# A change to a kernel

A Trainium2 kernel in raw Bass. Each change is traced through the code before it is run; then its result is given, and at the end why.

## The inputs

The reference program's inputs, by name, type and shape:

~~~text
x: float32 [4, 1024, 256]
ctx_1024: float32 [4, 77, 256]
mask_BxS2_bk0: bool [4, 77]
L0_attn_wq: float32 [1024, 256]
L0_attn_wk: float32 [1024, 256]
L0_attn_wv: float32 [1024, 256]
L0_attn_wo: float32 [256, 1024]
L0_xattn_Wq: float32 [256, 256]
L0_xattn_bq: float32 [256]
L0_xattn_Wkv: float32 [256, 512]
L0_xattn_bkv: float32 [512]
L0_xattn_Wo: float32 [256, 256]
L0_xattn_bo: float32 [256]
L0_ffn_w_red: float32 [256, 16]
L0_ffn_wg: float32 [8, 16]
L0_ffn_W1: float32 [8, 256, 512]
L0_ffn_b1: float32 [8, 512]
L0_ffn_W2: float32 [8, 512, 256]
L0_ffn_b2: float32 [8, 256]
L1_attn_W_qkv: float32 [256, 192]
L1_attn_b_qkv: float32 [192]
L1_attn_W_out: float32 [64, 256]
L1_attn_b_out: float32 [256]
L1_xattn_in_proj_weight: float32 [256, 768]
L1_xattn_in_proj_bias: float32 [768]
L1_xattn_out_proj_weight: float32 [256, 256]
L1_xattn_out_proj_bias: float32 [256]
L1_ffn_w_r: float32 [256, 1]
L1_ffn_b_r: float32 [1]
L1_ffn_W1: float32 [256, 1024]
L1_ffn_b1: float32 [1024]
L1_ffn_W2: float32 [1024, 256]
L1_ffn_b2: float32 [256]
~~~

## The kernel

This version passes the check below. Parts that the changes do not touch are left out, as marked.

~~~python
from contextlib import ExitStack
import concourse.bass as bass
from concourse import mybir
F32 = mybir.dt.float32
F32R = mybir.dt.float32r
BF16 = mybir.dt.bfloat16
I32 = mybir.dt.int32
ALU = mybir.AluOpType
ACT = mybir.ActivationFunctionType
AX = mybir.AxisListType
P = 128
D = 256
# ... lines 13 to 15 left out
        self.sems = sems
        self.count = {}
# ... lines 18 to 20 left out
    def inc(self, name, n=1):
        self.count[name] = self.count.get(name, 0) + n
    def at(self, name, back=0):
        value = self.count.get(name, 0) - back
        if self.reg is not None and self.per.get(name, 0):
            assert value > 0 or self.mute, name
            return self.reg * self.per[name] + value
        return value
# ... lines 29 to 34 left out
        self.count = dict(start)
# ... lines 36 to 39 left out
        self.count = {k: start.get(k, 0) + trips * n for k, n in per.items()}
class Writer(Tally):
    def __init__(self, nc, eng, role, sems, weights=0):
        super().__init__(sems)
        self.nc, self.eng, self.role = nc, eng, role
        self.weights = weights
    def on(self, role):
        return self.role == role and not self.mute
    def wait(self, name, value):
        if isinstance(value, int) and value <= 0:
            return
        self.eng.wait_ge(self.sems[name], value)
    def waits(self, *pairs):
        pairs = [(name, value if isinstance(value, int) else self.eng.to_reg(value)) for name, value in pairs]
        if not all(isinstance(value, int) for _, value in pairs):
            self.eng.wait_ge(self.sems["w"], self.weights)
        for name, value in pairs:
            self.wait(name, value)
    def fixed(self, value):
        return value if isinstance(value, int) else self.eng.snap(value)
# ... lines 60 to 65 left out
class Room:
    def __init__(self, nc, ctx, tag):
        self.nc, self.ctx, self.tag = nc, ctx, tag
        self.sems = []
# ... lines 70 to 73 left out
    def sb(self, name, shape, dt=F32):
        return self.ctx.enter_context(self.nc.sbuf_tensor(f"{self.tag}_{name}", shape, dt))
    def ps(self, name, shape, dt=F32):
        return self.ctx.enter_context(self.nc.psum_tensor(f"{self.tag}_{name}", shape, dt))
    def sem(self, name):
        self.sems.append(self.nc.alloc_semaphore(name=f"{self.tag}_{name}"))
        return self.sems[-1]
class Choice(Room):
    def __init__(self, nc, ctx, X, B, w_r, b_r, W1, b1, W2, b2):
        super().__init__(nc, ctx, "h")
        NT = X.shape[1]
# ... lines 85 to 87 left out
        self.w_r, self.b_r, self.W1, self.b1, self.W2, self.b2 = w_r, b_r, W1, b1, W2, b2
# ... lines 89 to 100 left out
        self.rows = self.sb("rows", [P, 2, S])
# ... lines 102 to 106 left out
        self.before = self.sb("before", [P, TB + 1])
# ... lines 108 to 112 left out
        self.at = self.sb("at", [P, NT], I32)
        self.xc = self.sb("xc", [P, 2, self.KEEP // P, D])
        self.bk = self.sb("bk", [P, NT], I32)
        self.weights = nc.dram_tensor("weights_scratch", (B, S), F32, kind="Internal").ap()
        self.apart = [nc.dram_tensor(f"chosen_in{b}", (S, D), F32, kind="Internal").ap() for b in range(B)]
        names = ["cst", "wr", "w", "pr", "wd", "col", "cnt", "selb", "sel", "pd", "at", "bk"]
        names += [f"{n}{b}" for n in ("out", "rows", "sc", "x") for b in range(B)]
        self.s = {n: self.sem(n) for n in names}
# ... lines 121 to 126 left out
        eng.affine_select(out=self.trib[:, :], in_=self.trib[:, :], compare_op=ALU.is_ge, fill=0.0, base=-1,
                          pattern=[[1, P]], channel_multiplier=-1).then_inc(self.s["cst"], 1)
        eng.tensor_copy(self.li[:, :], self.place[:, :]).then_inc(self.s["cst"], 1)
# ... lines 130 to 136 left out
    def weigh(self, w, b, k):
# ... lines 138 to 140 left out
        if w.on("vector"):
# ... lines 142 to 144 left out
            w.eng.tensor_tensor(self.prod[:, :, :], self.X[:, t:t + 2, :], self.wrow[:, :].unsqueeze(1).to_broadcast([P, 2, D]),
                                ALU.mult).then_inc(self.s["pr"], 1)
            w.eng.wait_ge(self.s["pr"], n + 1)
# ... lines 148 to 158 left out
    def read(self, w, b):
        if w.on("sync"):
# ... lines 161 to 163 left out
            w.eng.dma_start(self.rows[:, b % 2, :], self.weights[b, :].partition_broadcast(P)).then_inc(self.s[f"rows{b}"], 16)
    def count(self, w, b, t):
        n = b * self.TB + t
        if w.on("vector"):
            w.eng.wait_ge(self.s["col"], b + 1)
            w.eng.wait_ge(self.s[f"rows{b}"], 16)
# ... lines 170 to 184 left out
    def rank(self, w, b, ps):
        TB = self.TB
        w.eng.wait_ge(self.s["selb"], b + 1)
        w.eng.matmul(ps[:, 0:TB + 1], self.trib[:, :], self.selb[:, b, :], start=True, stop=False)
        for t in range(TB):
            last = w.eng.matmul(ps[:, t + 1:TB + 1], self.onesb[:, :], self.selb[:, b, t:t + 1].to_broadcast([P, TB - t]),
                                start=False, stop=t == TB - 1)
        return last
    def places(self, w, b):
        TB, k = self.TB, 5 * b
        cols = slice(b * TB, (b + 1) * TB)
        if w.on("vector"):
            w.eng.scalar_tensor_tensor(out=self.u[:, :], in0=self.li[:, :], scalar=self.before[:, TB:TB + 1],
                                       in1=self.before[:, 0:TB], op0=ALU.add, op1=ALU.subtract).then_inc(self.s["pd"], 1)
            w.eng.wait_ge(self.s["pd"], k + 1)
            w.eng.tensor_tensor(self.d0[:, :], self.before[:, 0:TB], self.u[:, :], ALU.subtract).then_inc(self.s["pd"], 1)
# ... lines 201 to 205 left out
            w.eng.tensor_copy(self.at[:, cols], self.dest[:, :]).then_inc(self.s["at"], 1)
# ... lines 207 to 211 left out
    def scatter(self, w, b, t):
        if w.on("gpsimd"):
            n = b * self.TB + t
            w.eng.wait_ge(self.s["at"], b + 1)
            w.eng.indirect_dma_start(self.apart[b], bass.IndirectOffsetOnAxis(ap=self.at[:, n:n + 1], axis=0), self.X[:, n, :], None)\
# ... lines 217 to 222 left out
def make_identity(pool, tile, sem):
    pool.memset(tile[:, :], 0.0).then_inc(sem, 1)
    pool.wait_ge(sem, 1)
    pool.affine_select(out=tile[:, :], in_=tile[:, :], compare_op=ALU.not_equal, fill=1.0, base=0,
                       pattern=[[-1, P]], channel_multiplier=1).then_inc(sem, 1)
def layer0_self_attention(nc, x, wqT, wkT, wvT, woT, y):
    TOK = x.shape[0]
    HD = 64
    SEG = wqT.shape[1] // HD
    ROWS = SEG * HD
    GH = 4
    GT = GH * HD
    NG = TOK // GT
    KC = ROWS // P
# ... lines 237 to 247 stand in the diff
        xs = m.sb("xs", [P, 2, D])
# ... lines 249 to 255 stand in the diff
        kA = m.sb("kA", [P, 2, ROWS], F32R)
        kB = m.sb("kB", [P, 2, ROWS], F32R)
        vd = m.sb("vd", [P, 2, KC, HD])
        pr = m.sb("pr", [P, RING, ROWS])
        total = m.sb("total", [P, 2, ROWS])
        nmax = m.sb("nmax", [P, 2, KC])
        nT = m.sb("nT", [KC, 2, P])
        rowmask = m.sb("rowmask", [KC, KC, P], mybir.dt.bfloat16)
        oU = m.sb("oU", [P, 512])
        turned = m.sb("turned", [P, 512])
        rec = m.sb("rec", [P, 512])
        inv = m.sb("inv", [P, 512 // 32])
        oT = m.sb("oT", [P, 2, KC, P])
        res = m.sb("res", [P, 2, D])
        bst = m.sb("bst", [P, 2, 6])
        mv = m.sb("mv", [P, 2, 2])
        rstd = m.sb("rstd", [P, 2, 4])
        zero = m.sb("zero", [P, 1])
        mhalf = m.sb("mhalf", [P, 1])
        eps = m.sb("eps", [P, 1])
        idle = m.sb("idle", [1, 1])
        psS = m.ps("psS", [P, 2, 2, 512])
# ... lines 278 to 284 stand in the diff
        def task_list():
            slots = dict(zip(PLACES, QK, strict=True))
            slots[0, "3d"] = slots[2, "3b"] = ("O",)
            slots[2, "3"] = ("T",)
            for n, place in enumerate(((0, "k6"), (1, "k1"), (2, "k6"), (2, "k7"))):
# ... lines 290 to 297 stand in the diff
                row, slot = w.fixed(g % NG * GT), w.fixed(g % XB)
                w.waits(("var", w.at("var")), ("mi", w.at("mi")))
                w.eng.dma_start(xg[:, bass.ds(slot, 1), :, :],
                                x[bass.ds(row, GT), :].rearrange("(t p) c -> p t c", p=P)).then_inc(sems["x"], 16)
# ... lines 302 to 313 stand in the diff
                w.wait("md", w.at("md", back[0]))
                w.wait("ma", w.at("ma", back[1]))
                if kind == "T":
                    w.wait("x", w.at("x"))
                    for cc in range(2):
                        for tt in range(2):
# ... lines 320 to 335 stand in the diff
                            last = w.eng.matmul(ps[:, :], xp[:, cc, tt * P:(tt + 1) * P], wp[:, cc, c2 * 512:(c2 + 1) * 512],
                                                start=n == 0 and cc == 0, stop=n == 2 and cc == 1)
                elif kind == "S":
                    w.wait("ad", w.at("ad", 3 if more else 0))
                    for q in range(2):
                        last = w.eng.matmul(ps[q * HD:(q + 1) * HD, :], ones[:, :], total[:, buf, q * 512:(q + 1) * 512],
                                            start=True, stop=True)
                elif kind == "O":
                    w.wait("w", 16)
                    w.wait("ot", w.at("ot"))
                    for c in range(KC):
                        last = w.eng.matmul(ps[:, 0:D], oT[:, buf, c, :], wo[:, c, :], start=c == 0, stop=c == KC - 1)
                last.then_inc(sems["mi"], 1)
            w.inc("mi")
            if kind == "T":
                if w.on("scalar"):
                    w.wait("mi", w.at("mi"))
                    w.wait("xl", w.at("xl"))
                    w.eng.activation(xT[:, :, :].rearrange("p a b -> p (a b)"), ps[:, :], ACT.Copy).then_inc(sems["ma"], 1)
                    w.eng.activation(xh[:, :, :].rearrange("p a b -> p (a b)"), ps[:, :], ACT.Copy).then_inc(sems["ma"], 1)
                if w.on("vector"):
                    w.wait("ma", w.at("ma", -2))
                    w.eng.tensor_tensor(xl[:, :, :].rearrange("p a b -> p (a b)"), xT[:, :, :].rearrange("p a b -> p (a b)"),
                                        xh[:, :, :].rearrange("p a b -> p (a b)").bitcast(F32), ALU.subtract).then_inc(sems["xl"], 1)
# ... lines 360 to 382 stand in the diff
                    w.wait("bv", w.at("bv"))
                    w.wait("mi", w.at("mi"))
                    w.eng.activation(vg[:, tt, c2 * 512:(c2 + 1) * 512], ps[:, :], ACT.Copy).then_inc(sems["ma"], 1)
            elif kind == "S":
                if w.on("vector"):
                    w.wait("mi", w.at("mi"))
                    w.eng.transpose(turned[:, :], ps[:, :]).then_inc(sems["md"], 1)
            elif kind == "O":
                if w.on("vector"):
                    w.wait("mi", w.at("mi"))
                    w.wait("yo", w.at("yo"))
                    xr = xg[:, bass.ds(G % XB, 1), buf, :].rearrange("p a c -> p (a c)")
                    w.eng.tensor_tensor(res[:, buf, :], ps[:, 0:D], xr, ALU.add).then_inc(sems["md"], 1)
            w.inc("ma" if kind in "TV" else "md")
        def moments(w, buf):
            if w.on("vector"):
                w.wait("md", w.at("md"))
                w.link(w.eng.bn_stats(bst[:, buf, :], res[:, buf, :]), "dv")
                w.eng.memset(idle[:, :], 0.0)
                w.eng.bn_aggr(mv[:, buf, :], bst[:, buf, :]).then_inc(sems["var"], 1)
# ... lines 403 to 405 left out
        def root(w, buf):
            if w.on("gpsimd"):
                w.wait("y", w.at("y"))
                w.wait("var", w.at("var"))
                w.link(w.eng.tensor_tensor(rstd[:, buf, 0:1], mv[:, buf, 1:2], eps[:, :], ALU.add), "pl")
                w.link(w.eng.tensor_tensor(rstd[:, buf, 1:2], rstd[:, buf, 0:1], mhalf[:, :], ALU.pow), "pl")
                w.link(w.eng.tensor_tensor(rstd[:, buf, 2:3], mv[:, buf, 0:1], rstd[:, buf, 1:2], ALU.mult), "pl")
                w.eng.tensor_tensor(rstd[:, buf, 3:4], zero[:, :], rstd[:, buf, 2:3], ALU.subtract).then_inc(sems["rstd"], 1)
            else:
                w.inc("pl", 3)
            w.inc("rstd")
        def norm_out(w, G, buf):
            if w.on("scalar"):
                w.wait("rstd", w.at("rstd"))
                w.eng.activation(res[:, buf, :], res[:, buf, :], ACT.Identity, bias=rstd[:, buf, 3:4],
                                 scale=rstd[:, buf, 1:2]).then_inc(sems["y"], 1)
            w.inc("y")
            if w.on("sync"):
                row = w.fixed(G * GT + buf * P)
# ... lines 425 to 441 stand in the diff
                tt, half = j // 2, j % 2
                for c2 in range(2):
                    w.eng.dma_start(vd[c2 * HD:(c2 + 1) * HD, b, :, :],
                                    vg[half * HD:(half + 1) * HD, tt, c2 * 512:(c2 + 1) * 512]
                                    .rearrange("p (k d) -> p k d", d=HD)).then_inc(sems["bv"], 16)
            w.inc("bv", 2 * 16)
        def largest(w, i, b, back=None):
            u, half = i // 2, i % 2
            if w.on("tensor"):
                if i == 0:
                    w.wait(f"a{b}", w.at(f"a{b}"))
                    w.wait("mn", w.at("mn"))
                if back is not None:
                    w.wait("md", w.at("md", back))
                w.wait("mxr", w.at("mxr", 1))
                w.eng.matmul(psX[:, half, :], qA[:, b, u * P:(u + 1) * P], kA[:, b, half * 512:(half + 1) * 512],
                             start=True, stop=True).then_inc(sems["mx"], 1)
            w.inc("mx")
            if w.on("vector"):
                w.wait("mx", w.at("mx"))
                w.eng.tensor_reduce(nmax[:, half, u:u + 1], psX[:, half, :], AX.X, ALU.max, negate=True)\
                    .then_inc(sems["mxr"], 1)
            w.inc("mxr")
        def max_rows(w, b):
            if w.on("tensor"):
                w.wait("mxr", w.at("mxr"))
                for half in range(2):
                    last = w.eng.transpose(psX[0:KC, 0, half * P:(half + 1) * P], nmax[:, half, :], ident[:, :])
                last.then_inc(sems["mt"], 1)
            w.inc("mt")
            if w.on("vector"):
                w.wait("mt", w.at("mt"))
                w.link(w.eng.tensor_copy(nT[:, 0, :], psX[0:KC, 0, 0:P]), "dv")
                w.eng.tensor_tensor(nT[:, 1, :], nT[:, 0, :], psX[0:KC, 0, P:2 * P], ALU.min).then_inc(sems["mn"], 1)
            else:
                w.inc("dv")
            w.inc("mn")
        def masked(w, b):
            if w.on("vector"):
                w.wait("mn", w.at("mn"))
                w.eng.tensor_tensor(qB[0:KC, b, :].rearrange("p (u q) -> p u q", q=P),
                                    nT[:, 1, :].unsqueeze(1).to_broadcast([KC, KC, P]), rowmask[:, :, :], ALU.mult)\
                    .then_inc(sems["mb"], 1)
            w.inc("mb")
        def scores(w, kc, b, a):
            half = kc % 2
            if w.on("tensor"):
# ... lines 489 to 492 left out
                elif kc == 0:
                    w.wait("mb", w.at("mb"))
                kt, qt = (kB, qB) if a else (kA, qA)
                for q in range(2):
                    last = w.eng.matmul(psS[:, half, q, :], kt[:, b, kc * P:(kc + 1) * P], qt[:, b, q * 512:(q + 1) * 512],
# ... lines 498 to 503 left out
            n = w.count.get("e", 0) % RING
            if w.on("scalar"):
                w.wait("s", w.at("s"))
                w.wait("pv", w.at("pv", {0: 3, 1: 2}.get(kc, 1 - kc % 2)))
# ... lines 508 to 511 left out
        def add_up(w, kc, buf):
# ... lines 513 to 515 left out
            if w.on("gpsimd"):
# ... lines 517 to 522 left out
                w.eng.tensor_tensor(total[:, buf, :], first, pr[:, n, :], ALU.add).then_inc(sems["ad"], 1)
            w.inc("ad")
        def values(w, kc, b):
            n = w.count.get("pv", 0) % RING
            if w.on("tensor"):
                if kc == 0:
                    w.wait("bv", w.at("bv"))
                    w.wait("nm", w.at("nm"))
                w.wait("e", w.at("pv", -1))
                for q in range(2):
                    last = w.eng.matmul(psO[q * HD:(q + 1) * HD, :], vd[:, b, kc, :], pr[:, n, q * 512:(q + 1) * 512],
# ... lines 534 to 536 left out
        def take_out(w):
            if w.on("scalar"):
                w.wait("pv", w.at("pv"))
                w.wait("ot", w.at("ot"))
                w.eng.activation(oU[:, :], psO[:, :], ACT.Copy).then_inc(sems["nm"], 1)
            w.inc("nm")
        def turn_back(w):
            if w.on("vector"):
                w.wait("md", w.at("md"))
# ... lines 546 to 559 left out
        def group(w, G, first=False, left=2):
            last = left == 0
            for j in range(GH):
                more = not (last and j == GH - 1)
                b, nb = j % 2, (j + 1) % 2
                old = not (first and j == 0)
                def step(i):
                    if not more:
                        return
                    before = (j - 1) % GH
                    back = None
                    if (i == 0 and (before, "3c") in SLOTS) or (i == 1 and (before, "3c") not in SLOTS):
                        back = int((before, "3d") in SLOTS and not (first and j == 1))
                    if i == 13 and (j, "2b") in SLOTS:
                        back = 0
                    largest(w, i, nb, back)
                def piece(where, bank=None, under=(0, 0)):
                    task = SLOTS.get((j, where))
                    ahead = 2 if task == ("T",) or j == 3 else 1
                    if task is None or (not old if task[0] == "O" else ahead > left):
                        return under
                    if task[0] == "O":
                        misc(w, task, G - (j == 0), 1 if j == 0 else 0, bank=bank, back=under)
                    else:
                        misc(w, task, G + ahead, (G + ahead) % 2, bank=bank, back=under)
                    return under[0] + int(task[0] in "QKO"), under[1] + {"T": 2, "V": 1}.get(task[0], 0)
                for p in range(KC // 2):
                    for kc in (2 * p, 2 * p + 1):
                        scores(w, kc, b, 0)
                        step(2 * kc)
                        scores(w, kc, b, 1)
                        add_up(w, kc, j % 2)
                        outs = j % 2 == 1 and not (first and j == 1)
                        if outs and kc == 2:
                            root(w, 1 if j == 1 else 0)
# ... lines 595 to 601 stand in the diff
                        piece(f"k{kc}")
                        if old and kc == 4:
                            turn_back(w)
                        if old and kc == 5:
                            divide(w, (j - 1) % GH)
                    if p == 1:
                        piece("1")
                    if p in (1, 2):
                        values(w, 2 * p - 2, b)
                        values(w, 2 * p - 1, b)
                        if p == 1 and old:
                            misc(w, ("S",), G, (j + 1) % 2)
                        if p == 1 and more:
                            build_v(w, (j + 1) % GH, nb)
                    if p == 2:
                        under = piece("2")
                        if w.on("tensor") and (j, "2b") in SLOTS:
                            w.wait("mxr", w.at("mxr"))
                        piece("2b", bank=psX[:, 1, :], under=under)
# ... lines 621 to 623 left out
                if more:
                    max_rows(w, nb)
                rest_first = left > 0 and SLOTS.get((j, "3"), ("T",))[0] in "QK"
                if more and not rest_first:
                    masked(w, nb)
                first_d, first_a = under = piece("3")
                if more and rest_first:
                    masked(w, nb)
                under = piece("3b", bank=psX[:, 1, :], under=under)
                if w.on("tensor") and (j, "3c") in SLOTS:
                    w.wait("mn", w.at("mn"))
                under = piece("3c", bank=psX[:, 0, :], under=under)
                piece("3d", under=(under[0] - first_d, under[1] - first_a))
                if j == 1 and not last:
                    load_x(w, G + 2)
        def walk(w):
            banks = [psS[:, i // 2, i % 2, :] for i in range(4)] + [psX[:, i, :] for i in range(2)] + [psM[:, :]]
# ... lines 641 to 656 stand in the diff
                for c2 in range(2):
                    misc(w, ("V", tt, c2), 0, 0, bank=banks[2 * tt + c2], back=(0, 2 * tt + c2))
            build_v(w, 0, 0)
            if w.role == "tensor":
                w.wait("md", w.at("md"))
            ahead = [t for t, place in zip(QK, PLACES, strict=True) if place[0] == 3]
            for i in range(2 * KC):
                largest(w, i, 0)
                if i == 3:
# ... lines 666 to 673 stand in the diff
                w.wait("md", w.at("md"))
            group(w, 0, first=True)
            w.loop(w.eng, NG - 3, lambda i: group(w, i + 1))
            group(w, NG - 2, left=1)
            group(w, NG - 1, left=0)
            misc(w, ("S",), NG - 1, 1, more=False)
            turn_back(w)
            divide(w, GH - 1)
            misc(w, ("O",), NG - 1, 1)
            moments(w, 1)
            root(w, 1)
            norm_out(w, NG - 1, 1)
            return w
        @block.sync
        def _(eng):
            w = walk(Writer(nc, eng, "sync", sems, weights=16))
# ... lines 690 to 692 left out
            make_identity(eng, ident, sems["cst"])
            eng.memset(mhalf[:, :], -0.5).then_inc(sems["cst"], 1)
            eng.memset(eps[:, :], EPS).then_inc(sems["cst"], 1)
            eng.memset(zero[:, :], 0.0).then_inc(sems["cst"], 1)
            eng.memset(rowmask[:, :, :], 0.0).then_inc(sems["cst"], 1)
            eng.wait_ge(sems["cst"], 6)
            eng.affine_select(out=rowmask[:, :, :], in_=rowmask[:, :, :], compare_op=ALU.not_equal, fill=1.0, base=0,
                              pattern=[[-1, KC], [0, P]], channel_multiplier=1).then_inc(sems["cst"], 1)
            eng.wait_ge(sems["cst"], 7)
            walk(Writer(nc, eng, "gpsimd", sems))
        @block.vector
        def _(eng):
            eng.memset(ones[:, :], 1.0).then_inc(sems["cstv"], 1)
            eng.memset(qB[0:HD, :, :].bitcast(F32), 0.0).then_inc(sems["cstv"], 1)
            eng.memset(kB[0:HD, :, :].bitcast(F32), 0.0).then_inc(sems["cstv"], 1)
            eng.wait_ge(sems["cstv"], 3)
            eng.memset(kB[0:KC, :, :].bitcast(F32), 1.0).then_inc(sems["cstv"], 1)
            eng.wait_ge(sems["cst"], 7)
# ... lines 711 to 718 stand in the diff
            walk(Writer(nc, eng, "scalar", sems))
        @block.tensor
        def _(eng):
            eng.wait_ge(sems["cst"], 2)
            eng.wait_ge(sems["cstv"], 4)
            walk(Writer(nc, eng, "tensor", sems))
def cross_attention(nc, tag, X, y, kv, w_q, b_q, w_k, b_k, w_v, b_v, w_o, b_o, mask, hall=None):
    B, TK, _ = kv.shape
    NT = X.shape[1]
    H, HD, R, NQ = 16, 16, 32, 4
    BT = 512
# ... lines 730 to 733 left out
    RB = 3
    NS = 16 * (4 if mask is not None else 3)
    K4 = NQ * TK
    with ExitStack() as ctx:
        m = Room(nc, ctx, tag)
        wq, wk = (m.sb(n, [P, 2, NQ * P]) for n in ("wq", "wk"))
        wv, wo = (m.sb(n, [P, 2, D]) for n in ("wv", "wo"))
        bq, bk = (m.sb(n, [P, NQ]) for n in ("bq", "bk"))
        bqs, bks = (m.sb(n, [P, NQ]) for n in ("bqs", "bks"))
        bv = m.sb("bv", [P, D])
# ... lines 744 to 750 left out
        mb = m.sb("mb", [TK, B])
# ... lines 752 to 754 left out
        xT = m.sb("xT", [P, 2, BT])
# ... lines 756 to 759 left out
        E = m.sb("E", [TK, 2, NQ, BT])
# ... lines 761 to 773 left out
        psS = m.ps("psS", [P, NQ, 512])
        psO = m.ps("psO", [P, 512])
        psM = m.ps("psM", [P, RB, 512])
        names = ("cst", "cstv", "x", "cx", "wk", "wq", "wv", "wo", "mi", "m0", "m1", "m2", "k", "kf", "kb", "qr", "qm", "s",
                 "ex", "pv", "tk", "dv", "ot", "xb", "var", "pl", "rstd", "y")
        sems = {n: m.sem(n) for n in names}
        block = ctx.enter_context(nc.Block())
        came = {}
        def bank(w):
            return w.count.get("mi", 0) % RB
        def turn_context(w, cc):
# ... lines 785 to 790 left out
                last.then_inc(sems["mi"], 1)
            w.inc("mi")
            if w.on("scalar"):
                w.wait("mi", w.at("mi"))
                w.eng.activation(cxT[:, cc, :], psM[:, k, 0:B * TK], ACT.Copy).then_inc(sems[f"m{k}"], 1)
            w.inc(f"m{k}")
            came["cx", cc] = (f"m{k}", w.at(f"m{k}"))
        def turn_mask(w):
# ... lines 799 to 803 left out
                last.then_inc(sems["mi"], 1)
            w.inc("mi")
            if w.on("vector"):
                w.wait("mi", w.at("mi"))
                w.eng.tensor_copy(mb[:, :], psM[0:TK, k, 0:B * P:P]).then_inc(sems[f"m{k}"], 1)
            w.inc(f"m{k}")
            came["mask"] = (f"m{k}", w.at(f"m{k}"))
        def keys(w):
            if w.on("tensor"):
                w.wait("wk", NS)
# ... lines 814 to 821 left out
            if w.on("scalar"):
                w.eng.wait_ge(sems["cstv"], 8)
# ... lines 824 to 828 left out
            if w.on("vector"):
                for c in range(NQ):
                    w.wait("kf", c + 1)
                    for i in range(4):
                        rows = slice(R * i, R * i + R)
# ... lines 834 to 841 left out
        def context_values(w, half):
            k = bank(w)
            if w.on("tensor"):
                w.wait("wv", 32)
# ... lines 846 to 851 left out
                last.then_inc(sems["mi"], 1)
            w.inc("mi")
            if w.on("vector"):
                w.wait("wv", 32)
# ... lines 856 to 871 left out
                last.then_inc(sems["mi"], 1)
# ... lines 873 to 879 left out
        def queries(w, n, c):
            k = bank(w)
            if w.on("tensor"):
                w.wait("wq", 16)
# ... lines 884 to 888 left out
                last.then_inc(sems["mi"], 1)
# ... lines 890 to 908 left out
                             kblk[:, c, b, :, :].rearrange("p i k -> p (i k)"), start=True, stop=True).then_inc(sems["mi"], 1)
# ... lines 910 to 916 left out
        def turn_max(w, n):
# ... lines 918 to 923 left out
                last.then_inc(sems["mi"], 1)
            w.inc("mi")
            if w.on("scalar"):
                w.wait("mi", w.at("mi"))
                w.wait("qm", w.at("qm"))
                w.eng.activation(nT[:, :], psM[0:H, k, :], ACT.Copy).then_inc(sems[f"m{k}"], 1)
# ... lines 930 to 935 left out
        def scores(w, n, c):
            b = n // BB
            seq = w.count.get("s", 0)
            if w.on("tensor"):
# ... lines 940 to 942 left out
                for i in range(4):
                    rows = slice(R * i, R * i + R)
# ... lines 945 to 948 left out
            if w.on("scalar"):
                w.wait("s", w.at("s"))
                w.wait("pv", seq - 1)
                out, src = (t.rearrange("p a b -> p (a b)") for t in (E[:, seq % 2, :, :], psS[0:TK, :, :]))
                if mask is not None:
                    if seq == 0:
                        w.wait(*came["mask"])
                    w.eng.activation(out, src, ACT.Exp, bias=mb[:, b:b + 1]).then_inc(sems["ex"], 1)
                else:
                    w.eng.activation(out, src, ACT.Exp).then_inc(sems["ex"], 1)
# ... lines 959 to 996 left out
        def outputs(w, n, half):
# ... lines 998 to 1008 left out
                last.then_inc(sems["mi"], 1)
# ... lines 1010 to 1026 left out
            if w.on("gpsimd"):
# ... lines 1028 to 1030 left out
                w.link(w.eng.tensor_tensor(rstd[:, half, 0, :], mv[:, half, :, 1], eps[:, :], ALU.add), "pl")
                w.link(w.eng.tensor_tensor(rstd[:, half, 1, :], rstd[:, half, 0, :], mhalf[:, :], ALU.pow), "pl")
                w.link(w.eng.tensor_tensor(rstd[:, half, 2, :], mv[:, half, :, 0], rstd[:, half, 1, :], ALU.mult), "pl")
                w.eng.tensor_tensor(rstd[:, half, 3, :], zero[:, :], rstd[:, half, 2, :], ALU.subtract).then_inc(sems["rstd"], 1)
# ... lines 1035 to 1044 left out
        def rank(w, b):
            k = bank(w)
            if w.on("tensor"):
                w.wait(f"m{k}", w.at(f"m{k}"))
                hall.rank(w, b, psM[:, k, :]).then_inc(sems["mi"], 1)
            w.inc("mi")
            if w.on("vector"):
                w.wait("mi", w.at("mi"))
                w.eng.tensor_copy(hall.before[:, :], psM[:, k, 0:hall.TB + 1]).then_inc(sems[f"m{k}"], 1)
# ... lines 1054 to 1181 left out
        def _(eng):
            eng.dma_start(cx[:, :, :], kv.rearrange("b k c -> k b c")).then_inc(sems["cx"], 16)
            eng.dma_start(wk[:, :, :], w_k.rearrange("(a p) o -> p a o", p=P)).then_inc(sems["wk"], 16)
            if y is not None:
                eng.dma_start(X[:, 0:4, :], y.rearrange("(t p) c -> p t c", p=P)[:, 0:4, :]).then_inc(sems["x"], 16)
            eng.dma_start(wv[:, :, :], w_v.rearrange("(a p) o -> p a o", p=P)).then_inc(sems["wv"], 16)
            eng.dma_start(bv[:, :], b_v.partition_broadcast(P)).then_inc(sems["wv"], 16)
# ... lines 1189 to 1197 left out
            make_identity(eng, ident, sems["cst"])
            eng.memset(mhalf[:, :], -0.5).then_inc(sems["cst"], 1)
            eng.memset(eps[:, :], EPS).then_inc(sems["cst"], 1)
            eng.memset(zero[:, :], 0.0).then_inc(sems["cst"], 1)
            eng.memset(kblk[:, :, :, :, :].rearrange("p c b i k -> p (c b i k)").bitcast(F32), 0.0).then_inc(sems["cst"], 1)
            eng.wait_ge(sems["cst"], 6)
            walk(Writer(nc, eng, "gpsimd", sems))
        @block.vector
        def _(eng):
            eng.memset(vP[:, :, :, :], 0.0).then_inc(sems["cstv"], 1)
            eng.wait_ge(sems["cstv"], 1)
            eng.memset(vP[:, :, :, HD:HD + 1], 1.0).then_inc(sems["cstv"], 1)
            eng.wait_ge(sems["cst"], 2)
            eng.tensor_reduce(sel0[:, :], ident[:, 0::R], AX.X, ALU.add).then_inc(sems["cstv"], 1)
            eng.tensor_reduce(sel17[:, :], ident[:, HD + 1::R], AX.X, ALU.add).then_inc(sems["cstv"], 1)
            eng.wait_ge(sems["wk"], NS)
            if mask is not None:
                eng.tensor_scalar(mbias[:, :, :], mraw[:, :].bitcast(mybir.dt.uint8).rearrange("p (b k) -> p b k", k=TK), FAR, None,
                                  ALU.mult).then_inc(sems["cstv"], 1)
            else:
                eng.memset(mbias[:, :, :], 0.0).then_inc(sems["cstv"], 1)
            eng.tensor_scalar(bqs[:, :], bq[:, :], SCALE, None, ALU.mult).then_inc(sems["cstv"], 1)
            eng.wait_ge(sems["cstv"], 6)
            eng.tensor_tensor(bqs[:, :], bqs[:, :], sel17[:, :].to_broadcast([P, NQ]), ALU.add).then_inc(sems["cstv"], 1)
            eng.tensor_tensor(bks[:, :], bk[:, :], sel0[:, :].to_broadcast([P, NQ]), ALU.add).then_inc(sems["cstv"], 1)
            eng.wait_ge(sems["cstv"], 8)
            eng.wait_ge(sems["cst"], 6)
            walk(Writer(nc, eng, "vector", sems))
        @block.scalar
        def _(eng):
            for t, src in ((bk, b_k), (bq, b_q)):
                eng.dma_start(t[:, :], src).then_inc(sems["wk"], 16)
            if mask is not None:
                eng.dma_start(mraw[:, :], mask.partition_broadcast(P)).then_inc(sems["wk"], 16)
            eng.dma_start(wq[:, :, :], w_q.rearrange("(a p) o -> p a o", p=P)).then_inc(sems["wq"], 16)
# ... lines 1233 to 1238 left out
            eng.wait_ge(sems["cst"], 2)
            walk(Writer(nc, eng, "tensor", sems))
GELU = ACT.Gelu
def sort_by_expert(nc, X, xT, w_red, wg, score, pos, rows, xs):
    NT = X.shape[1]
    E, G = wg.shape
    NJ = rows.shape[1]
    FILLS = 4
    PAIRS = NT // 2
    with ExitStack() as ctx:
# ... lines 1249 to 1260 left out
        mx = m.sb("mx", [P, NT])
# ... lines 1262 to 1274 left out
        at = m.sb("at", [P, NT, E])
# ... lines 1276 to 1287 left out
        sems = {n: m.sem(n) for n in names}
# ... lines 1289 to 1299 left out
        def turn(w, k):
# ... lines 1301 to 1308 left out
            dst = xT[:, :, k * 2 * P:(k + 1) * 2 * P]
            src = psT[:, k % 4, :].rearrange("p (c t) -> p c t", c=2)
# ... lines 1311 to 1344 left out
        def _(eng):
# ... lines 1346 to 1349 left out
            dst = xs.rearrange("(j p) c -> p j c", p=P)
# ... lines 1351 to 1355 left out
            make_identity(eng, ident, sems["cst"])
            eng.memset(half[:, :], 0.5).then_inc(sems["cst"], 1)
            for e in range(E):
                eng.memset(first[:, e:e + 1], float(E - e)).then_inc(sems["cst"], 1)
            eng.wait_ge(sems["cst"], C_HALF + E)
            eng.wait_ge(sems["nv"], 2)
            eng.tensor_tensor(nrm[:, 1:2], nrm[:, 0:1], half[:, :], ALU.pow).then_inc(sems["np"], 1)
            eng.memset(ones[:, :], 1.0).then_inc(sems["cst"], 1)
            eng.memset(tri[:, :], 1.0).then_inc(sems["cst"], 1)
            eng.iota(ints[:, 0:NJ], [[1, NJ]], base=0, channel_multiplier=0).then_inc(sems["cst"], 1)
            eng.iota(ints[:, NJ:NJ + NT], [[P, NT]], base=0, channel_multiplier=0).then_inc(sems["cst"], 1)
            eng.iota(ints[:, NJ + NT:], [[0, 1]], base=0, channel_multiplier=1).then_inc(sems["cst"], 1)
            eng.wait_ge(sems["cst"], C_SCAN - 1)
            eng.affine_select(out=tri[:, :], in_=tri[:, :], compare_op=ALU.is_ge, fill=0.0, base=-1,
                              pattern=[[1, P]], channel_multiplier=-1).then_inc(sems["cst"], 1)
# ... lines 1371 to 1391 left out
            eng.wait_ge(sems["cst"], C_IDENT)
# ... lines 1393 to 1472 left out
def chosen_mlp(nc, X, hall, back, out):
    B, TB, S, KEEP = hall.B, hall.TB, hall.S, hall.KEEP
# ... lines 1475 to 1477 left out
    GR = 4
    with ExitStack() as ctx:
        m = Room(nc, ctx, "f")
        ident = m.sb("ident", [P, P])
        xT = m.sb("xT", [P, 2, B * KEEP])
# ... lines 1483 to 1501 left out
        sems = {n: m.sem(n) for n in names}
# ... lines 1503 to 1601 left out
                w.link(w.eng.tensor_tensor(rs[:, q, 0, :], mv[:, q, :, 1], eps[:, :].to_broadcast([P, GR]), ALU.add), "pl")
# ... lines 1603 to 1610 left out
        def normed(w, b, k):
            q = (2 * b + k) % 2
            row = (b * TB + k * GR) * P
# ... lines 1614 to 1650 left out
            make_identity(eng, ident, sems["cst"])
            for t in range(2, TB):
                hall.scatter(w, 1, t)
            eng.memset(mhalf[:, :], -0.5).then_inc(sems["cst"], 1)
            eng.memset(eps[:, :], EPS).then_inc(sems["cst"], 1)
            eng.wait_ge(sems["cst"], 4)
# ... lines 1657 to 1741 left out
def layer1_self_attention(nc, X, xT, w_qkv, b_qkv, w_out, b_out, B):
    NT = X.shape[1]
    TB = NT // B
    S = TB * P
    HD = w_out.shape[0]
    KC = S // P
    SCALE = HD ** -0.5
    NW = 16 * 7
    with ExitStack() as ctx:
        m = Room(nc, ctx, "s")
        wq = m.sb("wq", [P, 2, HD])
# ... lines 1753 to 1762 left out
        pr = m.sb("pr", [P, 2, S])
# ... lines 1764 to 1780 left out
        psS = m.ps("psS", [P, 2, 2, 512])
# ... lines 1782 to 1785 left out
        sems = {n: m.sem(n) for n in names}
        block = ctx.enter_context(nc.Block())
        came = {}
        def bank(w):
# ... lines 1790 to 1798 left out
                last.then_inc(sems["mi"], 1)
# ... lines 1800 to 1807 left out
                                         bias=bq[r, :]).then_inc(sems["ch"], 1)
# ... lines 1809 to 1827 left out
                last.then_inc(sems["mi"], 1)
# ... lines 1829 to 1832 left out
                w.eng.activation(kA[0:HD, d, cols], psX[0:HD, k, :], ACT.Identity, bias=bkv[0:HD, :]).then_inc(sems["ch"], 1)
# ... lines 1834 to 1853 left out
                last.then_inc(sems["mi"], 1)
# ... lines 1855 to 1869 left out
                             start=True, stop=True).then_inc(sems["mi"], 1)
# ... lines 1871 to 1892 left out
                w.eng.transpose(psX[0:16, k, 0:P], m16[:, :].bitcast(F32), ident[:, :]).then_inc(sems["mi"], 1)
# ... lines 1894 to 1962 left out
                last.then_inc(sems["mi"], 1)
# ... lines 1964 to 1983 left out
                w.link(w.eng.tensor_tensor(rstd[:, h, 0, :], mv[:, h, :, 1], eps[:, :], ALU.add), "pl")
# ... lines 1985 to 2082 left out
        def _(eng):
            src = w_qkv.rearrange("(a p) o -> p a o", p=P)
# ... lines 2085 to 2128 left out
def expert_mlps(nc, xs, rows, W, os):
    NJ = rows.shape[1]
    SLOTS = 8
    LW = W.shape[1]
# ... lines 2133 to 2135 left out
    with ExitStack() as ctx:
        m = Room(nc, ctx, "e")
        ident = m.sb("ident", [P, P])
        wt = m.sb("wt", [P, SLOTS, LW])
        at = m.sb("at", [P, SLOTS, 1], I32)
        xg = m.sb("xg", [P, SLOTS, D])
        xT = m.sb("xT", [P, 2, 2, P])
# ... lines 2143 to 2154 left out
        def load(w, j, slot):
            if w.on("sync"):
                row = w.fixed(j * P)
# ... lines 2158 to 2173 left out
        def turn(w, slot):
            par = slot % 2
# ... lines 2176 to 2187 left out
        def up(w, slot, ahead=0):
            par = slot % 2
# ... lines 2190 to 2202 left out
        def turn_up(w, slot, later):
            par = slot % 2
# ... lines 2205 to 2219 left out
        def down(w, j, slot, later):
            par = slot % 2
# ... lines 2222 to 2234 left out
            if w.on("sync"):
                row = w.fixed(j * P)
# ... lines 2237 to 2239 left out
        def tile(w, j, slot, left=SLOTS):
            par = slot % 2
# ... lines 2242 to 2293 left out
def add_experts(nc, X, xT, score, pos, os, hall):
    NT = X.shape[1]
    GR = 4
    NG = NT // GR
    with ExitStack() as ctx:
# ... lines 2299 to 2357 left out
        def turn(w, j):
            for h in range(2):
                bank = 2 * (j % 2) + h
# ... lines 2361 to 2369 left out
                dst = xT[:, :, n * 2 * P:(n + 1) * 2 * P]
                src = psT[:, bank, :].rearrange("p (c t) -> p c t", c=2)
# ... lines 2372 to 2423 left out
def two_layers(nc, a, out):
    B, TK, _ = a["ctx"].shape
    TOK = a["x"].shape[0]
    NT = TOK // P
    E = a["L0_ffn_W"].shape[0] // P
    y = nc.dram_tensor("y_scratch", (TOK, D), F32, kind="Internal").ap()
    NJ = (NT + E - 1 + 7) // 8 * 8
# ... lines 2431 to 2433 left out
    with nc.sbuf_tensor("X", [P, NT, D], F32) as X, nc.sbuf_tensor("score", [P, NT], F32) as score, \
            nc.sbuf_tensor("pos", [P, NT], I32) as pos, nc.sbuf_tensor("rows", [P, NJ, 2], I32) as rows:
        cross_attention(nc, "c0", X, y, a["ctx"], *[a["L0_xattn_" + n] for n in ("Wq", "bq", "Wk", "bk", "Wv", "bv", "Wo", "bo")],
                        a["mask"])
        with nc.sbuf_tensor("xT0", [P, 2, TOK], F32) as xT:
            sort_by_expert(nc, X, xT, a["L0_ffn_w_red"], a["L0_ffn_wg"], score, pos, rows, sorted_in)
        expert_mlps(nc, sorted_in, rows, a["L0_ffn_W"], sorted_out)
        with ExitStack() as ctx:
            hall = Choice(nc, ctx, X, B, *[a["L1_ffn_" + n] for n in ("w_r", "b_r", "W1", "b1", "W2", "b2")])
            with nc.sbuf_tensor("xT1", [P, 2, TOK], F32) as xT:
# ... lines 2444 to 2448 left out
def kernel(**inputs):
# ... lines 2450 to 2476 left out
    w1, b1, w2, b2 = (i["L0_ffn_" + n] for n in ("W1", "b1", "W2", "b2"))
    E = w1.shape[0]
# ... lines 2479 to 2491 left out
~~~

## The check

Each version is built for the chip and then run in the instruction-level simulator with its race detector on. The run must end, and the outputs must be finite and agree with the reference within bounds. A version can fail by a data race, a semaphore race, a deadlock, NaN or inf, wrong values, a read of memory that it has not written, or a refusal by the build. The simulator fills memory that was never written with NaN and refuses most reads of bytes that still belong to an earlier tile.

## Change 1, to the kernel above

~~~diff
--- before.py
+++ after.py
@@ -237,11 +237,10 @@
     SCALE = HD ** -0.5
     RING = 4
     XB = 3
+    PIECES = 4
     with ExitStack() as ctx:
         m = Room(nc, ctx, "a")
-        wq = m.sb("wq", [P, 2, SEG * HD])
-        wk = m.sb("wk", [P, 2, SEG * HD])
-        wvh, wvl = (m.sb(n, [P, 2, SEG * HD], F32R) for n in ("wvh", "wvl"))
+        wqh, wql, wkh, wkl, wvh, wvl = (m.sb(n, [P, 2, SEG * HD], F32R) for n in ("wqh", "wql", "wkh", "wkl", "wvh", "wvl"))
         wo = m.sb("wo", [P, KC, D])
         ident = m.sb("ident", [P, P])
         ones = m.sb("ones", [P, HD])
@@ -249,7 +248,9 @@
         xg = m.sb("xg", [P, XB, 2, D])
         xT = m.sb("xT", [P, 2, GT])
         xh, xl = (m.sb(n, [P, 2, GT], F32R) for n in ("xh", "xl"))
-        qhi, qlo, khi, klo = (m.sb(n, [P, 2, GH, 512], F32R) for n in ("qhi", "qlo", "khi", "klo"))
+        ph, pl = (m.sb(n, [P, PIECES, GT], F32R) for n in ("ph", "pl"))
+        qhi, qlo, khi, klo = (nc.dram_tensor("a_" + n, (NG * GH * P, 512), F32, kind="Internal").ap()
+                              for n in ("qhi", "qlo", "khi", "klo"))
         vg = m.sb("vg", [P, 2, 2 * 512])
         qA = m.sb("qA", [P, 2, ROWS], F32R)
         qB = m.sb("qB", [P, 2, ROWS], F32R)
@@ -278,7 +279,7 @@
         psX = m.ps("psX", [P, 2, 512])
         psO = m.ps("psO", [P, 512])
         psM = m.ps("psM", [P, 512])
-        names = ("cst", "cstv", "wq", "wk", "wv", "w", "x", "mi", "md", "ma", "xl", "wh", "wl", "mn", "ch", "a0", "a1", "b0", "b1", "bv", "mx", "mxr", "mt", "mb", "s", "e",
+        names = ("cst", "cstv", "wq", "wk", "wv", "w", "so", "x", "mi", "md", "ma", "xl", "wh", "wl", "mn", "ch", "a0", "a1", "b0", "b1", "bv", "mx", "mxr", "mt", "mb", "s", "e",
                  "ad", "pv", "nm", "rec", "ot", "var", "pl", "rstd", "y", "yo", "dv")
         sems = {n: m.sem(n) for n in names}
         block = ctx.enter_context(nc.Block())
@@ -290,8 +291,8 @@
                 slots[place] = ("V", n // 2, n % 2)
             return slots
         QK = [("Q", c) for c in range(KC)] + [("K", c) for c in range(KC)]
-        PLACES = [(3, "1"), (3, "3"), (3, "3b"), (3, "3c"), (3, "3d"), (0, "1"), (0, "3"), (0, "3b"),
-                  (1, "1"), (1, "3"), (1, "3b"), (1, "3c"), (1, "3d"), (2, "1"), (2, "2"), (2, "2b")]
+        PLACES = [(3, "1"), (3, "3"), (3, "3b"), (3, "3c"), (3, "3d"), (0, "1"), (0, "2"), (0, "2b"), (0, "3"), (0, "3b"),
+                  (1, "1"), (1, "3"), (1, "3b"), (1, "3c"), (1, "3d"), (2, "1")]
         SLOTS = task_list()
         def load_x(w, g):
             if w.on("sync"):
@@ -302,12 +303,7 @@
                 w.eng.dma_start(xs[:, :, :], x[bass.ds(row, GT), :].rearrange("(t p) c -> p t c", p=P))\
                     .then_inc(sems["x"], 16)
             w.inc("x", 32)
-        def taken(w):
-            w.wait("a0", w.at("a0", 8 * 16))
-            w.wait("b0", w.at("b0", 4 * 16))
-            w.wait("a1", w.at("a1"))
-            w.wait("b1", w.at("b1"))
-        def misc(w, what, G, buf, more=True, bank=None, back=(0, 0), fresh=False):
+        def misc(w, what, G, buf, more=True, bank=None, back=(0, 0)):
             kind = what[0]
             ps = psM if bank is None else bank
             if w.on("tensor"):
@@ -320,16 +316,18 @@
                             last = w.eng.transpose(ps[:, (2 * cc + tt) * P:(2 * cc + tt + 1) * P],
                                                    xs[:, tt, cc * P:(cc + 1) * P], ident[:, :])
                 elif kind in "QK":
-                    wt = wq if kind == "Q" else wk
+                    hi, lo = (wqh, wql) if kind == "Q" else (wkh, wkl)
                     c = what[1]
-                    if what == ("Q", 0) or what == ("K", 0):
-                        w.wait("w" + kind.lower(), 16)
-                    for cc in range(2):
-                        last = w.eng.matmul(ps[:, 0:GT], wt[:, cc, c * P:(c + 1) * P], xT[:, cc, :],
-                                            start=cc == 0, stop=cc == 1)
+                    w.wait("xl", w.at("xl"))
+                    if c == 0:
+                        w.wait("wl", 1 if kind == "Q" else 2)
+                    for n, (wp, xp) in enumerate(((hi, xh), (hi, xl), (lo, xh))):
+                        for cc in range(2):
+                            last = w.eng.matmul(ps[:, 0:GT], wp[:, cc, c * P:(c + 1) * P], xp[:, cc, :],
+                                                start=n == 0 and cc == 0, stop=n == 2 and cc == 1)
                 elif kind == "V":
                     _, tt, c2 = what
-                    w.wait("wl", 1)
+                    w.wait("wl", 3)
                     w.wait("xl", w.at("xl"))
                     for n, (xp, wp) in enumerate(((xh, wvh), (xh, wvl), (xl, wvh))):
                         for cc in range(2):
@@ -360,23 +358,23 @@
                 w.inc("xl")
                 w.inc("ma")
             elif kind in "QK":
-                hi, lo = (qhi, qlo) if kind == "Q" else (khi, klo)
-                c = what[1]
-                src = ps[:, 0:GT].rearrange("p (h t) -> p h t", t=HD)
-                def dst(t):
-                    v = t[:, bass.ds(buf, 1), :, c * HD:(c + 1) * HD]
-                    return v.rearrange("p b h t -> p (b h) t")
+                n = w.count.get("ch", 0) % PIECES
                 if w.on("scalar"):
-                    if what == ("Q", 0) and not fresh:
-                        taken(w)
                     w.wait("mi", w.at("mi"))
-                    w.eng.activation(dst(hi), src, ACT.Copy).then_inc(sems["ch"], 1)
+                    w.wait("so", w.at("so", (PIECES - 1) * 2 * 16))
+                    w.eng.activation(ph[:, n, :], ps[:, 0:GT], ACT.Copy).then_inc(sems["ch"], 1)
                 w.inc("ch")
                 if w.on("vector"):
-                    if what == ("Q", 0) and not fresh:
-                        taken(w)
                     w.wait("ch", w.at("ch"))
-                    w.eng.tensor_tensor(dst(lo), src, dst(hi).bitcast(F32), ALU.subtract).then_inc(sems["md"], 1)
+                    w.eng.tensor_tensor(pl[:, n, :], ps[:, 0:GT], ph[:, n, :].bitcast(F32), ALU.subtract)\
+                        .then_inc(sems["md"], 1)
+                if w.on("sync"):
+                    c, row = what[1], w.fixed(G * (GH * P))
+                    w.waits(("md", w.at("md", -1)))
+                    for t, src in ((qhi, ph), (qlo, pl)) if kind == "Q" else ((khi, ph), (klo, pl)):
+                        w.eng.dma_start(t[bass.ds(row, GH * P), c * HD:(c + 1) * HD].rearrange("(h p) t -> p h t", p=P),
+                                        src[:, n, :].bitcast(F32).rearrange("p (h t) -> p h t", t=HD)).then_inc(sems["so"], 16)
+                w.inc("so", 2 * 16)
             elif kind == "V":
                 _, tt, c2 = what
                 if w.on("scalar"):
@@ -425,17 +423,16 @@
                 w.waits(("y", w.at("y")))
                 w.eng.dma_start(y[bass.ds(row, P), :], res[:, buf, :]).then_inc(sems["yo"], 16)
             w.inc("yo", 16)
-        def build(w, gbuf, j, b):
+        def build(w, G, j, b):
             if w.on("sync"):
-                gbuf = w.fixed(gbuf)
-                w.waits(("md", w.at("md")), ("s", w.at("s")))
+                row = w.fixed(G * (GH * P) + j * P)
+                w.waits(("so", w.at("so")), ("s", w.at("s")))
                 for t, rows, src, n in ((qA, 0, qhi, "a"), (kA, 0, khi, "a"), (qA, HD, qhi, "a"), (kA, HD, klo, "a"),
                                         (kB, HD, khi, "b"), (qB, HD, qlo, "b")):
-                    for par in range(2):
-                        w.eng.dma_start(t[rows:rows + HD, b, par * 512:(par + 1) * 512].bitcast(F32),
-                                        src[par * HD:(par + 1) * HD, bass.ds(gbuf, 1), j, :].bitcast(F32)).then_inc(sems[f"{n}{b}"], 16)
-            w.inc(f"a{b}", 8 * 16)
-            w.inc(f"b{b}", 4 * 16)
+                    w.eng.dma_start(t[rows:rows + HD, b, :].bitcast(F32).rearrange("p (s n) -> p s n", n=512),
+                                    src[bass.ds(row, P), :].rearrange("(s p) n -> p s n", p=HD)).then_inc(sems[f"{n}{b}"], 16)
+            w.inc(f"a{b}", 4 * 16)
+            w.inc(f"b{b}", 2 * 16)
         def build_v(w, j, b):
             if w.on("sync"):
                 w.waits(("ma", w.at("ma")), ("pv", w.at("pv", 1)))
@@ -595,7 +592,7 @@
                         if outs and kc == 5:
                             norm_out(w, G - (j == 1), 1 if j == 1 else 0)
                         if kc == KC - 1 and not (last and j >= 2):
-                            build(w, (G + (j + 2) // GH) % 2, (j + 2) % GH, b)
+                            build(w, G + (j + 2) // GH, (j + 2) % GH, b)
                         step(2 * kc + 1)
                         if outs and kc == 1:
                             moments(w, 1 if j == 1 else 0)
@@ -641,16 +638,18 @@
             load_x(w, 0)
             misc(w, ("T",), 0, 0)
             load_x(w, 1)
+            weights = ((wqh, wql, pr[:, 0:2, :]), (wkh, wkl, pr[:, 2:4, :]), (wvh, wvl, total[:, :, :]))
             for i in range(2 * KC):
-                if i == KC and w.on("scalar"):
-                    w.wait("wv", 16)
-                    w.eng.activation(wvh[:, :, :], pr[:, 0:2, :], ACT.Copy).then_inc(sems["wh"], 1)
-                if i == KC and w.on("vector"):
-                    w.wait("wv", 16)
-                    w.wait("wh", 1)
-                    w.eng.tensor_tensor(wvl[:, :, :], pr[:, 0:2, :], wvh[:, :, :].bitcast(F32), ALU.subtract)\
-                        .then_inc(sems["wl"], 1)
-                misc(w, ("QK"[i // KC], i % KC), 0, 0, bank=banks[i % 7], back=(min(i, 6), 0), fresh=True)
+                if i in (0, 3, KC):
+                    n = (0, 3, KC).index(i)
+                    hi, lo, full = weights[n]
+                    if w.on("scalar"):
+                        w.wait(("wq", "wk", "wv")[n], 16)
+                        w.eng.activation(hi[:, :, :], full, ACT.Copy).then_inc(sems["wh"], 1)
+                    if w.on("vector"):
+                        w.wait("wh", n + 1)
+                        w.eng.tensor_tensor(lo[:, :, :], full, hi[:, :, :].bitcast(F32), ALU.subtract).then_inc(sems["wl"], 1)
+                misc(w, ("QK"[i // KC], i % KC), 0, 0, bank=banks[i % 7], back=(min(i, 6), 0))
             build(w, 0, 0, 0)
             build(w, 0, 1, 1)
             for tt in range(2):
@@ -666,8 +665,7 @@
                     misc(w, ("T",), 1, 1)
                 if i >= 5 and i % 2 and ahead:
                     n = (i - 5) // 2
-                    misc(w, ahead.pop(0), 1, 1, bank=psS[:, n // 2, n % 2, :] if n < 4 else psM[:, :], back=(min(n, 4), 0),
-                         fresh=True)
+                    misc(w, ahead.pop(0), 1, 1, bank=psS[:, n // 2, n % 2, :] if n < 4 else psM[:, :], back=(min(n, 4), 0))
             max_rows(w, 0)
             masked(w, 0)
             if w.role == "tensor":
@@ -711,8 +709,8 @@
             walk(Writer(nc, eng, "vector", sems))
         @block.scalar
         def _(eng):
-            for t, src, n in ((wq, wqT, "wq"), (wk, wkT, "wk"), (pr[:, 0:2, :], wvT, "wv")):
-                eng.dma_start(t if n == "wv" else t[:, :, :], src.rearrange("(a p) o -> p a o", p=P)).then_inc(sems[n], 16)
+            for t, src, n in ((pr[:, 0:2, :], wqT, "wq"), (pr[:, 2:4, :], wkT, "wk"), (total[:, :, :], wvT, "wv")):
+                eng.dma_start(t, src.rearrange("(a p) o -> p a o", p=P)).then_inc(sems[n], 16)
             eng.dma_start(wo[:, :, :], woT.rearrange("(c p) e -> p c e", p=P)).then_inc(sems["w"], 16)
             eng.preload_act_table(ACT.Exp)
             eng.wait_ge(sems["cstv"], 4)
~~~

### Trace

1. The diff, in order:
   - The SBUF tiles `wq`, `wk` become `wqh, wql, wkh, wkl` in F32R, and `PIECES = 4` appears.
   - `qhi, qlo, khi, klo` move from SBUF to internal DRAM of (NG·512, 512). Rings `ph`, `pl` of four [P, 256] slots appear.
   - A semaphore `so` is added.
   - `PLACES` moves two tasks from (2,"2"), (2,"2b") to (0,"2"), (0,"2b").
   - `taken` and `fresh` go.
   - The Q and K matmuls become six products. V waits `wl` 3.
   - The Q/K evacuation writes `ph`, `pl`, and sync stores them to DRAM.
   - `build` loads from DRAM after `so`. Its counts fall to 4·16 and 2·16.
   - The prologue splits three weights, staged in `pr` and `total`.

2. Space. Four tiles of 2·4·512·4 bytes = 16 KiB each leave SBUF. Two extra 8 KiB weight tiles and two 4 KiB rings arrive. The sum falls, so no limit is approached.

3. Weight staging. The scalar queue loads `pr[:, 0:2, :]`, `pr[:, 2:4, :]` and `total`. At i = 0, 3, 8 scalar waits `wq`, `wk`, `wv` at 16 and increments `wh`. Vector waits `wh` n+1, so it too comes after the load. Tensor waits `wl` 1 for Q 0, 2 for K 0 and 3 for V. Each count matches. Could exp overwrite `pr` too early? Tensor waits the full `md` in the prologue, and vector reached those `md` increments after the three splits. Exp waits `s`, and the gpsimd sums into `total` come later still. This closes.

4. Matmul operands. Q and K now read `xh` and `xl`, after `w.wait("xl", w.at("xl"))`. The next T overwrites `xh` after `w.wait("mi", w.at("mi"))`, which covers all earlier matmuls. The `xl` write follows `ma`. The accumulation uses start only at n = 0, cc = 0 and stop at n = 2, cc = 1, in 256 columns of one bank. All operands are F32R, as in the V path. Nothing is left open here.

5. Layout. A piece c is [128, 256], viewed as (h t) with t = 64. The store goes to rows G·512 + h·128 + p, columns c·64 onward. `build` reads rows G·512 + j·128 as "(s p) n" with p = 64, giving partition p and half s. The old code took `par * HD` partitions for half par, which is the same mapping. `a` receives four DMAs and `b` two, as counted.

6. Schedule. `PLACES` has 5 + 5 + 5 + 1 = 16 entries. Group G+1 is complete at (2,"1"), while its first `build` is at j = 2, kc = 7. The `build` waits the full `so` count. V of the group at (2,k6), (2,k7) comes before T at (2,"3"). Distinct groups use distinct DRAM rows, so removing `taken` leaves no overwrite there. The piece at (0,"2b") uses `psX[:, 1, :]` after `mxr`, and `step(13)` waits `md` with back 0 for j = 0. This holds.

7. Deadlock. Every wait in the walk names an increment earlier in the walk, or in the same task. `w.at("md", -1)` is count + 1, met by the vector subtraction just traced. Sync reaches the store of piece k−4 before anything later is needed from it. `build` waits `s`, already issued by tensor in walk order. No cycle appears. In the loop `so` grows 16·32 = 512 per trip, and 16 pieces is a multiple of 4, so the slot is the same each trip.

8. Ring reuse. Scalar runs `w.wait("so", w.at("so", (PIECES - 1) * 2 * 16))` before writing `ph[:, n, :]`. With k earlier pieces the value is 32k − 96:
   - k = 0..3: zero or negative, no wait, four fresh slots.
   - k = 4: value 32, slot 0, which needs both stores of piece 0.
   - k = 5: value 64, slot 1.
   - k = 15: value 384, slot 3, which needs pieces 0 to 11.

   As arithmetic the number is right. The question is whether 32 can mean only piece 0.

9. Who can have raised `so` by then? Sync waits only `md` between stores. For pieces 0 to 3 it waits md 1, 2, 3, 4 and issues eight DMAs, each adding 16. It never waits `so` between them. Scalar arrives at k = 4 after `mi` of piece 4, which tensor can issue into another bank without any store having landed. So up to 128 may be coming on `so` while the wait asks for 32. The increments of pieces 1, 2 and 3 may fill it while a store of piece 0 is still reading `ph[:, 0, :]`.

10. Does the sync queue order those completions? The Trainium skill's DMA page says completion is not FIFO per issuing engine, and that two DMAs in flight on one semaphore can fill each other's count; it asks for one semaphore per in-flight slot. Even one DMA's 16 is made of increments from independent engines. No other line orders it: scalar waits on neither `md` of these stores' completion nor on a `build`. Full-count waits, as in `build`, are not affected, because all increments are needed.

11. Steady trips. Pieces "3", "3b", "3c", "3d" of j = 3 follow one another closely, and the next `build` wait on `so` lies at kc = 7 of the following head. Three later pieces can again be in flight behind the fourth last. The same ambiguous wait recurs. The old partial wait `w.at("a0", 8 * 16)` differed: an earlier build had been consumed by tensor before the next was issued through `s`.

12. Weighing. Data mapping, weights, banks, space and progress close. What remains is the partial `so` wait, first at k = 4 with value 32, which different increments can meet. The overwritten `ph` and `pl` slots would be a data race as a consequence, but the wait itself is the first thing a detector meets. The forecast is a semaphore race, with some doubt whether the checker treats the DMAs of one queue as ordered.

Verdict before the run: it fails with a semaphore race (chance of passing: 17 in 100).

### Result

The version failed with a semaphore race.

~~~text
SemaphoreRace: Activation (I-2532) waits for semaphore $106 a_so >= 32, which can be met by SP (I-58) (incremented it to 16), SP (I-59) (incremented it to 32) and also by SP (I-64) (incremented it to 80), SP (I-65) (incremented it to 96): on hardware the wait may pass after either.
~~~

## Trying a fix

Steps 8 to 10 found it: `a_so >= 32` guards slot 0 at k = 4, yet SP's I-64 and I-65, reaching 80 and 96 for piece 2, can fill it instead of I-58 and I-59. Each slot needs its own semaphore; `build` must wait for all four.

~~~diff
--- before.py
+++ after.py
@@ -280,5 +280,5 @@
         psO = m.ps("psO", [P, 512])
         psM = m.ps("psM", [P, 512])
-        names = ("cst", "cstv", "wq", "wk", "wv", "w", "so", "x", "mi", "md", "ma", "xl", "wh", "wl", "mn", "ch", "a0", "a1", "b0", "b1", "bv", "mx", "mxr", "mt", "mb", "s", "e",
+        names = ("cst", "cstv", "wq", "wk", "wv", "w", "so0", "so1", "so2", "so3", "x", "mi", "md", "ma", "xl", "wh", "wl", "mn", "ch", "a0", "a1", "b0", "b1", "bv", "mx", "mxr", "mt", "mb", "s", "e",
                  "ad", "pv", "nm", "rec", "ot", "var", "pl", "rstd", "y", "yo", "dv")
         sems = {n: m.sem(n) for n in names}
@@ -362,5 +362,5 @@
                 if w.on("scalar"):
                     w.wait("mi", w.at("mi"))
-                    w.wait("so", w.at("so", (PIECES - 1) * 2 * 16))
+                    w.wait(f"so{n}", w.at(f"so{n}"))
                     w.eng.activation(ph[:, n, :], ps[:, 0:GT], ACT.Copy).then_inc(sems["ch"], 1)
                 w.inc("ch")
@@ -374,6 +374,6 @@
                     for t, src in ((qhi, ph), (qlo, pl)) if kind == "Q" else ((khi, ph), (klo, pl)):
                         w.eng.dma_start(t[bass.ds(row, GH * P), c * HD:(c + 1) * HD].rearrange("(h p) t -> p h t", p=P),
-                                        src[:, n, :].bitcast(F32).rearrange("p (h t) -> p h t", t=HD)).then_inc(sems["so"], 16)
-                w.inc("so", 2 * 16)
+                                        src[:, n, :].bitcast(F32).rearrange("p (h t) -> p h t", t=HD)).then_inc(sems[f"so{n}"], 16)
+                w.inc(f"so{n}", 2 * 16)
             elif kind == "V":
                 _, tt, c2 = what
@@ -427,5 +427,5 @@
             if w.on("sync"):
                 row = w.fixed(G * (GH * P) + j * P)
-                w.waits(("so", w.at("so")), ("s", w.at("s")))
+                w.waits(*((f"so{k}", w.at(f"so{k}")) for k in range(PIECES)), ("s", w.at("s")))
                 for t, rows, src, n in ((qA, 0, qhi, "a"), (kA, 0, khi, "a"), (qA, HD, qhi, "a"), (kA, HD, klo, "a"),
                                         (kB, HD, khi, "b"), (qB, HD, qlo, "b")):
~~~

Each slot wait now asks for every increment issued on its semaphore; the next stores on it follow `ch` and `md`, hence follow that wait. The four counts in `build` are also complete, and each grows by 128 per trip. New risks are three more semaphores, more registers live in `waits` on sync, and a second fault that the race hid in the new DRAM path. A pass is likelier than not. Chance of passing: 77 in 100.

The patched version passed the check.

The run confirms that four per-slot semaphores with complete counts clear the reported race; the patched version was not run on a chip. This cures the fault and gives up no part of the change, at the price of three more semaphores. "Each slot needs its own semaphore" is too strong: sync could instead wait the full `so` count before each piece's stores, which would give up their overlap.

## Why change 1 failed

The deciding rule is on the Trainium skill's DMA page: completion is not FIFO per issuing engine, so DMAs in flight on one semaphore can fill each other's count. Before the change no store read the pieces: they stayed in SBUF, and `taken` waited for the builds that read them.

A chip can be harmed: the activation, and then the subtraction, may overwrite a slot that a store is still reading, so wrong pieces reach DRAM. The damage itself was not run.

The trace in hindsight. The forecast was right. Steps 8 and 9 decided it and hold: a partial count at k = 4, against eight stores issued with only `md` waits between them. Step 10 added the completion rule. The result settles the doubt in step 12: the checker does not take the completions of these DMAs as ordered because they share a queue. The recurrence in step 11 is not named by the message, but the repair covers it with the same lines. That the patched version passed agrees with the closings on space, layout, schedule and progress, which the patch leaves in place.

To carry over. When a change adds a ring drained or filled by DMAs that share one semaphore, check whether each partial-count wait can be met by later DMAs already in flight; if it can, the count does not show which slot is free.
